# A change to a kernel

A Trainium2 kernel in raw Bass. Each change is traced through the code before it is run; then its result is given, and at the end why.

## The inputs

The reference program's inputs, by name, type and shape:

~~~text
x: float32 [4, 512, 128]
ctx_1024: float32 [4, 154, 128]
mask_BxS2_ff1: float32 [4, 154]
mask_Bx1xSxS2_ff0: float32 [4, 1, 512, 154]
L0_xattn_wq: float32 [128, 128]
L0_xattn_wk: float32 [128, 128]
L0_xattn_wv: float32 [128, 128]
L0_xattn_wo: float32 [128, 128]
L0_xattn_bo: float32 [128]
L0_xattn_ln_gamma: float32 [128]
L0_xattn_ln_beta: float32 [128]
L1_xattn_sa_wq: float32 [128, 128]
L1_xattn_sa_bq: float32 [128]
L1_xattn_sa_wk: float32 [128, 128]
L1_xattn_sa_bk: float32 [128]
L1_xattn_sa_wv: float32 [128, 128]
L1_xattn_sa_bv: float32 [128]
L1_xattn_sa_wo: float32 [128, 128]
L1_xattn_sa_bo: float32 [128]
L1_xattn_ca_wq: float32 [128, 128]
L1_xattn_ca_bq: float32 [128]
L1_xattn_ca_wk: float32 [128, 128]
L1_xattn_ca_bk: float32 [128]
L1_xattn_ca_wv: float32 [128, 128]
L1_xattn_ca_bv: float32 [128]
L1_xattn_ca_wo: float32 [128, 128]
L1_xattn_ca_bo: float32 [128]
L1_xattn_ln1_g: float32 [128]
L1_xattn_ln1_b: float32 [128]
L1_xattn_ln2_g: float32 [128]
L1_xattn_ln2_b: float32 [128]
L1_xattn_ln3_g: float32 [128]
L1_xattn_ln3_b: float32 [128]
L1_xattn_router_w: float32 [128, 8]
L1_xattn_router_b: float32 [8]
L1_xattn_e_w1: float32 [8, 128, 512]
L1_xattn_e_b1: float32 [8, 512]
L1_xattn_e_w2: float32 [8, 512, 128]
L1_xattn_e_b2: float32 [8, 128]
L2_xattn_ln1_g: float32 [128]
L2_xattn_ln1_b: float32 [128]
L2_xattn_ln2_g: float32 [128]
L2_xattn_ln2_b: float32 [128]
L2_xattn_ln3_g: float32 [128]
L2_xattn_ln3_b: float32 [128]
L2_xattn_a1_wq: float32 [128, 128]
L2_xattn_a1_wk: float32 [128, 128]
L2_xattn_a1_wv: float32 [128, 128]
L2_xattn_a1_wo: float32 [128, 128]
L2_xattn_a1_bo: float32 [128]
L2_xattn_a2_wq: float32 [128, 128]
L2_xattn_a2_wk: float32 [128, 128]
L2_xattn_a2_wv: float32 [128, 128]
L2_xattn_a2_wo: float32 [128, 128]
L2_xattn_a2_bo: float32 [128]
L2_xattn_ff_w1: float32 [128, 1024]
L2_xattn_ff_b1: float32 [1024]
L2_xattn_ff_w2: float32 [512, 128]
L2_xattn_ff_b2: float32 [128]
L2_xattn_d_q1: float32 [1]
L2_xattn_d_k1: float32 [1]
L2_xattn_d_v1: float32 [1]
L2_xattn_d_w1: float32 [1]
L2_xattn_d_q2: float32 [1]
L2_xattn_d_k2: float32 [1]
L2_xattn_d_v2: float32 [1]
L2_xattn_d_w2: float32 [1]
L3_xattn_ln1_w: float32 [128]
L3_xattn_ln2_w: float32 [128]
L3_xattn_Wq: float32 [128, 1024]
L3_xattn_Wk: float32 [128, 256]
L3_xattn_Wv: float32 [128, 256]
L3_xattn_Wo: float32 [1024, 128]
L3_xattn_Wgate: float32 [128, 512]
L3_xattn_Wup: float32 [128, 512]
L3_xattn_Wdown: float32 [512, 128]
~~~

## The kernel

This version passes the check below. Parts that the changes do not touch are left out, as marked.

~~~python
import concourse.bass as bass
import numpy as np
from concourse import mybir
from contextlib import ExitStack
B, TOKENS, CTX, D = 4, 512, 154, 128
P = 128
HEADS, HD = 16, 8
TILES = TOKENS // P
CTX_TAIL = CTX - P
GQ_HEADS, KV_HEADS, GQ_HD = 16, 4, 64
EXPERTS, FF = 8, 512
CH = FF // P
ROUND = 1.5 * 2.0 ** 23
HALF_ROUND = 1024.0
LOWEST = -1.0e30
STEPS = HEADS * 2
COLS = ["L1_xattn_sa_bq", "L1_xattn_sa_bk", "L1_xattn_ca_bq", "L1_xattn_ca_bk",
        "L0_xattn_ln_gamma", "L0_xattn_ln_beta", "L1_xattn_ln1_g", "L1_xattn_ln1_b", "L1_xattn_ln2_g",
        "L1_xattn_ln2_b", "L2_xattn_ln1_g", "L2_xattn_ln1_b", "L2_xattn_ln2_g", "L2_xattn_ln2_b",
        "L2_xattn_ln3_g", "L2_xattn_ln3_b", "L3_xattn_ln1_w", "L3_xattn_ln2_w"]
ROWS = ["L1_xattn_sa_bv", "L1_xattn_ca_bv", "L0_xattn_bo", "L1_xattn_sa_bo", "L1_xattn_ca_bo", "L2_xattn_a1_bo", "L2_xattn_a2_bo", "L2_xattn_ff_b2",
        "L0_xattn_ln_gamma", "L0_xattn_ln_beta", "L1_xattn_ln1_g", "L1_xattn_ln1_b", "L1_xattn_ln2_g",
        "L1_xattn_ln2_b", "L1_xattn_ln3_g", "L1_xattn_ln3_b"]
STEPS_SIZES = ["L2_xattn_d_q1", "L2_xattn_d_k1", "L2_xattn_d_v1", "L2_xattn_d_w1",
               "L2_xattn_d_q2", "L2_xattn_d_k2", "L2_xattn_d_v2", "L2_xattn_d_w2"]
class Attention:
    def __init__(self, index, name, cross, bias=False, masked=False, quant=0, causal=False, grouped=False):
        self.index, self.name, self.cross, self.bias, self.masked = index, name, cross, bias, masked
        self.quant, self.causal, self.grouped = quant, causal, grouped
        self.base = index * STEPS
        self.hT = (1, 2, 3, 5, 6, 8)[index]
        self.quant_base = (index - 3) * STEPS
        self.exact = index < 3
        self.lag = 3 if quant else 2
        if self.exact:
            self.steps = [(p, h) for h in range(HEADS) for p in range(2)]
        else:
            self.steps = [(p, h) for p in range(2) for h in range(HEADS)]
    def keys(self, p):
        return CTX if self.cross else (2 * P * (p + 1) if self.causal else TOKENS)
    def key_tiles(self, p):
        n = self.keys(p)
        return [(k, min(P, n - k * P)) for k in range((n + P - 1) // P)]
    def chunks(self, p):
        t, per = self.key_tiles(p), (4 if self.quant else 2)
        return [t[i:i + per] for i in range(0, len(t), per)]
    def units(self):
        out = []
        for g in range(GROUPS):
            if self.cross:
                out.append((g, None, [(1, 0, 0)]))
                out += [(g, h, [(0, 0, 0)]) for h in range(4 * g, 4 * g + 4)]
            else:
                for h in range(4 * g, 4 * g + 4):
                    out += [(g, h, [(0, 0, 0)]), (g, h, [(1, P, 0), (3, 3 * P, 3 * P)]), (g, h, [(2, 2 * P, 0)])]
        return out
GROUPS = HEADS // 4
Q_TERMS = [0, 0, 1, 0, 2, 1, 1, 2]
K_TERMS = [0, 1, 0, 2, 0, 1, 2, 1]
STACK = len(Q_TERMS) * HD
ATTNS = [Attention(0, "L0", cross=True, masked=True),
         Attention(1, "L1 self", cross=False, bias=True, causal=True),
         Attention(2, "L1 cross", cross=True, bias=True),
         Attention(3, "L2 self", cross=False, quant=1),
         Attention(4, "L2 cross", cross=True, quant=2),
         Attention(5, "L3", cross=True, masked=True, grouped=True)]
UNITS = {a.index: a.units() for a in ATTNS[:3]}
UNIT_BASE = {0: 0, 1: len(UNITS[0]), 2: len(UNITS[0]) + len(UNITS[1])}
ACT_STACKS = HEADS - 2
def columns(pieces):
    k, q, at = pieces[-1]
    return at + TOKENS - q
def count_chunks():
    number, copied, n, by = {}, [], 0, {"act": 0, "dve": 0}
    for a in ATTNS[3:]:
        for i, (p, _) in enumerate(a.steps):
            number[a.index, i] = list(range(n, n + len(a.chunks(p))))
            for _ in a.chunks(p):
                who = "act" if n % 2 and not a.quant else "dve"
                by[who] += 1
                copied.append((who, by[who]))
                n += 1
    return number, copied
CHUNK, COPIED = count_chunks()
POST_NORMS = ["L0_xattn_ln_gamma", "L1_xattn_ln1_g", "L1_xattn_ln2_g", "L1_xattn_ln3_g"]
POST_BIAS = ["L0_xattn_ln_beta", "L1_xattn_ln1_b", "L1_xattn_ln2_b", "L1_xattn_ln3_b"]
HT_SCALE = {2: "L0_xattn_ln_gamma", 3: "L1_xattn_ln1_g", 4: "L1_xattn_ln2_g", 5: "L2_xattn_ln1_g",
            6: "L2_xattn_ln2_g", 7: "L2_xattn_ln3_g", 8: "L3_xattn_ln1_w", 9: "L3_xattn_ln2_w"}
HT_BIAS = {2: "L0_xattn_ln_beta", 3: "L1_xattn_ln1_b", 4: "L1_xattn_ln2_b", 5: "L2_xattn_ln1_b",
           6: "L2_xattn_ln2_b", 7: "L2_xattn_ln3_b"}
SUM_BIAS = {1: "L0_xattn_bo", 2: "L1_xattn_sa_bo", 3: "L1_xattn_ca_bo", 5: "L2_xattn_a1_bo", 6: "L2_xattn_a2_bo",
            7: "L2_xattn_ff_b2"}
def build(nc, io, out):
    fp32, bf16, fp16, u32 = mybir.dt.float32, mybir.dt.bfloat16, mybir.dt.float16, mybir.dt.uint32
    ALU, ACT, AX = mybir.AluOpType, mybir.ActivationFunctionType, mybir.AxisListType
    ctx = ExitStack()
    with ctx:
        def sb(name, shape, dt=fp32):
            return ctx.enter_context(nc.sbuf_tensor(name, shape, dt))
        def sem(name):
            return ctx.enter_context(nc.semaphore(name))
        ident = sb("ident", [P, P])
        ident_half = sb("ident_half", [P, P], fp16)
        ident_bf = sb("ident_bf", [P, P], bf16)
        causalT = sb("causalT", [P, P], bf16)
        causal = sb("causal", [P, 2 * P], bf16)
# ... lines 107 to 154 left out
        mask_add = sb("mask_add", [P, TILES, CTX])
        k4_codes = sb("k4_codes", [P, 4, TOKENS], bf16)
        gq_qT = sb("gq_qT", [P, GQ_HEADS // 2, TOKENS])
        gq_o = sb("gq_o", [P, TILES, GQ_HEADS * GQ_HD])
# ... lines 159 to 171 left out
        top_rows = gq_v[:, :, :].rearrange("p a b -> p (a b)").bitcast(bf16).rearrange("p (a q) -> p a q", a=2)
        ones = sb("ones", [P, 4, P], bf16)
        ones_tail = sb("ones_tail", [P, 4, 32], bf16)
        v_wide = sb("v_wide", [P, TILES, 2, HEADS // 2 * (P + HD)])
# ... lines 176 to 189 left out
        turn = place.rearrange("p (a q) -> p a q", a=2)
        pT = k4_codes[:, :, :].rearrange("p a b -> p (a b)").bitcast(fp32).rearrange("p (a b q) -> p a b q", a=2, b=2)
        place = gq_o[:, 2:4, :].rearrange("p a b -> p (a b)").bitcast(bf16)
        pT_codes = place[:, 0:4 * TOKENS].rearrange("p (a b q) -> p a b q", a=2, b=TILES)
# ... lines 194 to 215 left out
        score = [ctx.enter_context(nc.psum_tensor(f"score{i}", [P, 2, 512], fp32)) for i in range(2)]
        trans = [ctx.enter_context(nc.psum_tensor(f"trans{i}", [P, 512], fp32)) for i in range(2)]
        acc = ctx.enter_context(nc.psum_tensor("acc", [P, 512], fp32))
        misc = ctx.enter_context(nc.psum_tensor("misc", [P, 512], fp32))
# ... lines 220 to 222 left out
        def one_bank(i, j):
            return score[i % 2][:, 0, j * CTX:(j + 1) * CTX]
# ... lines 225 to 308 left out
        def whole(t):
            return t[tuple(slice(None) for _ in t.shape)]
        def col(name):
            n = COLS.index(name)
            return cols[:, n:n + 1]
        def row_all(name):
            return rows[:, ROWS.index(name):ROWS.index(name) + 1, :].to_broadcast([P, TILES, D])
# ... lines 316 to 318 left out
        SEQUENCE_LOADS = 10
        def load_sequence(sp, one, arrived):
            col_dram = io["mask_BxS2_ff1"][one, :].rearrange("a k -> k a")
            for dst, src in [(x[:, :, :], x_dram[one, :, :, :].rearrange("a p t d -> p (a t) d")),
                             (ctx_in[:, 0, :], io["ctx_1024"][one, 0:P, :].rearrange("a p d -> p (a d)")),
                             (ctx_in[0:CTX_TAIL, 1, :], io["ctx_1024"][one, P:CTX, :].rearrange("a p d -> p (a d)")),
                             (pad_rep[:, :],
                              io["mask_BxS2_ff1"][one, :].rearrange("a k -> (a k)").partition_broadcast(P)),
                             (mask_add[:, :, :], mask_dram[one, :, :, :].rearrange("a p t k -> p (a t) k")),
                             (pad_col[:, 0:1], col_dram[0:P, :])] +\
                            [(pad_col[32 * j:32 * j + CTX_TAIL, 1:2], col_dram[P:CTX, :]) for j in range(4)]:
                sp.dma_start(dst, src).then_inc(arrived, 16)
        with nc.Block() as once:
# ... lines 332 to 337 left out
            for a, pre in enumerate(["L0_xattn_", "L1_xattn_sa_", "L1_xattn_ca_", "L2_xattn_a1_", "L2_xattn_a2_"]):
                for n, w in enumerate(["wq", "wk", "wv", "wo"]):
                    loads.append((attn_w[a][:, n, :], io[pre + w]))
            late_loads = [(e_b2, io["L1_xattn_e_b2"]), (e_w1, io["L1_xattn_e_w1"].rearrange("e d f -> d e f")),
                          (e_w2, io["L1_xattn_e_w2"].rearrange("e (c p) d -> p e c d", p=P)),
                          (ff_w1, io["L2_xattn_ff_w1"]),
                          (ff_w2, io["L2_xattn_ff_w2"].rearrange("(c p) d -> p c d", p=P)),
                          (gq_wv, io["L3_xattn_Wv"]), (gq_wo, io["L3_xattn_Wo"].rearrange("(c p) d -> p c d", p=P)),
                          (w_gate, io["L3_xattn_Wgate"]), (w_up, io["L3_xattn_Wup"]),
                          (w_down, io["L3_xattn_Wdown"].rearrange("(c p) d -> p c d", p=P))]
            late_weights = 16 * len(late_loads)
            @once.scalar
            def _(act):
                act.wait_ge(weights_in, 16 * len(loads))
                for dst, src in late_loads:
                    act.dma_start(whole(dst), src).then_inc(late_weights_in, 16)
            @once.sync
            def _(sp):
                for dst, src in loads:
                    sp.dma_start(dst if isinstance(dst, bass.AP) else whole(dst), src).then_inc(weights_in, 16)
                sp.wait_ge(ctx_in_cleared, 1)
                load_sequence(sp, bass.ds(0, 1), first_in)
                sp.wait_ge(first_in, SEQUENCE_LOADS * 16)
            @once.gpsimd
            def _(pool):
                nc.gpsimd.memset(ones[:, :, :], 0.0)
                nc.gpsimd.memset(ctx_in[:, :, :], 0.0)
                nc.gpsimd.memset(k4_codes[:, :, :], 0.0)
                nc.gpsimd.memset(pad_col[:, :], 1.0).then_inc(ctx_in_cleared, 1)
                nc.gpsimd.memset(gq_kT[:, :, :, :], 0.0)
                nc.gpsimd.memset(k_stack_ctx[:, :, :], 0.0)
                nc.gpsimd.memset(ctxT_tail4[:, :, :], 0.0)
                nc.gpsimd.memset(top_cols[:, :, :, :, :], 0.0)
                nc.gpsimd.memset(v_wide[:, :, :, :], 0.0).then_inc(cleared, 1)
                nc.gpsimd.memset(v_tail[:, :, :], 0.0).then_inc(cleared, 1)
                nc.gpsimd.memset(ones_tail[:, :, :], 0.0).then_inc(cleared, 1)
                pool.wait_ge(cleared, 3)
                wide = v_wide[:, :, :, :].rearrange("p t g (h c) -> p (t g) h c", c=P + HD)
                nc.gpsimd.memset(wide[:, :, :, P // 2:P // 2 + HD], 1.0)
            @once.vector
            def _(dve):
                for side, terms in (("q", Q_TERMS), ("k", K_TERMS)):
                    ins = nc.vector.memset(select[side][:, :, :], 0.0)
                ins.then_inc(select_cleared, 1)
                dve.wait_ge(weights_in, 16 * len(loads))
                dve.wait_ge(select_cleared, 1)
                dve.wait_ge(cleared, 3)
                for j in range(4):
                    nc.vector.memset(ones[32 * j:32 * j + 3, j, :], 1.0)
                    nc.vector.memset(ones_tail[32 * j:32 * j + 3, j, 0:CTX_TAIL], 1.0)
                for h in range(HEADS):
                    rows_h = slice(32 * (h % 4), 32 * (h % 4) + CTX_TAIL)
                    at = P // 2 + HD * (h % (HEADS // 2))
                    nc.vector.memset(v_tail[rows_h, h // 4, at:at + HD], 1.0)
                which = logits[:, :, :].rearrange("p a b -> p (a b)")
                nc.vector.tensor_reduce(which, ident[:, :].rearrange("p (c w) -> p w c", w=32), axis=AX.X, op=ALU.add)\
                    .then_inc(select_cleared, 1)
                dve.wait_ge(select_cleared, 2)
                for side, terms in (("q", Q_TERMS), ("k", K_TERMS)):
                    for n, part in enumerate(terms):
                        for two in range(2):
                            r = slice(32 * part, 32 * part + 32)
                            dst = select[side][r, two, :].rearrange("p (s n d) -> p s n d", s=2, d=HD)[:, :, n, :]
                            nc.vector.tensor_copy(
                                dst, which[r, 16 * two:16 * two + 16].rearrange("p (s d) -> p s d", d=HD))
                nc.vector.tensor_copy(ident_half[:, :], ident[:, :])
                nc.vector.tensor_copy(ident_bf[:, :], ident[:, :])
                nc.vector.tensor_copy(causal[:, :], causal_f[:, :])
                nc.vector.tensor_copy(causalT[:, :], causalT_f[:, :])
                nc.vector.memset(minus_half[:, :], -0.5).then_inc(out_written, 16)
                nc.vector.reciprocal(inv_sizes[:, :], sizes[:, :])
                for n, name in enumerate(["L1_xattn_sa_bq", "L1_xattn_ca_bq"]):
                    nc.vector.tensor_scalar(q_bias[:, n:n + 1], col(name), float(HD) ** -0.5, None, ALU.mult)
                for n in range(2):
                    q, k, vv, w = (sizes[:, 4 * n + i:4 * n + i + 1] for i in range(4))
                    nc.vector.tensor_scalar(exp_scale[:, n:n + 1], q, k, float(HD) ** -0.5, ALU.mult, ALU.mult)
                    nc.vector.tensor_scalar(out_scale[:, n:n + 1], vv, w, None, ALU.mult)
                half = GQ_HD // 2
                wq3 = gq_wq[:, :].rearrange("p (h d) -> p h d", d=GQ_HD)
                wqr = gq_wq_rot[:, :].rearrange("p (h d) -> p h d", d=GQ_HD)
                nc.vector.tensor_scalar(wqr[:, :, 0:half], wq3[:, :, half:], -1.0, None, ALU.mult)
                nc.vector.tensor_copy(wqr[:, :, half:], wq3[:, :, 0:half])
                wk3 = gq_wk_raw[:, :].rearrange("p (h d) -> p h d", d=GQ_HD)
                for twin in range(2):
                    nc.vector.tensor_copy(gq_wk[:, :, twin, :], wk3)
                    nc.vector.tensor_scalar(gq_wk_rot[:, :, twin, 0:half], wk3[:, :, half:], -1.0, None, ALU.mult)
                    nc.vector.tensor_copy(gq_wk_rot[:, :, twin, half:], wk3[:, :, 0:half])
        def copy_chunk(copy, s, c, tiles):
            full = [k for k, m in tiles if m == P]
            if full:
                ins = copy(pT[:, s % 2, full[0]:full[-1] + 1, :],
                           trans[c % 2][:, 0:2 * P * len(full)].rearrange("p (k q) -> p k q", q=2 * P))
            if len(full) < len(tiles):
                at = 2 * P * len(full)
                ins = copy(pT[0:CTX_TAIL, s % 2, tiles[-1][0], :], trans[c % 2][0:CTX_TAIL, at:at + 2 * P])
            return ins
        with nc.Fori(0, B) as b:
          with nc.Block() as block:
            @block.sync
            def _(sp):
                for a in ATTNS[:3]:
                    for n, side in enumerate("kq"):
                        sp.wait_ge(parts_ready, 2 * a.index + n + 1)
                        m = CTX if side == "k" and a.cross else TOKENS
                        for g in range(2, GROUPS):
                            for part in range(3):
                                sp.dma_start(fours[side][32 * part:32 * part + 32, g, 0:m],
                                             parts[side][32 * g:32 * g + 32, part, 0:m]).then_inc(four_moved[g], 16)
                sp.wait_ge(normed_ready, 9)
                sp.wait_ge(resid_ready, 8)
                load_sequence(sp, bass.ds((b + 1) % B, 1), next_in)
                sp.wait_ge(summed, 5)
                sp.dma_start(out_dram[bass.ds(b, 1), :, :, :].rearrange("a p t d -> p (a t) d"), y[:, :, :])\
                    .then_inc(out_written, 16)
                sp.wait_ge(next_in, SEQUENCE_LOADS * 16)
            @block.tensor
            def _(pe):
                def raise_tiles(src):
                    for t in range(TILES):
                        ins = nc.tensor.transpose(misc[:, t * P:(t + 1) * P], src[:, t, :], ident[:, :])
                    return ins
                def keep_clock(n):
                    for _ in range(n):
                        nc.tensor.matmul(trans[1][:, :], ident_bf[:, :], k4_codes[:, 0, :], start=True, stop=True)
                def raise_context(src, bank):
                    nc.tensor.transpose(bank[:, 0:P], src[:, 0, :], ident[:, :])
                    return nc.tensor.transpose(bank[:, P:CTX], src[0:CTX_TAIL, 1, :], ident[0:CTX_TAIL, 0:CTX_TAIL])
                def raise_normed(n):
                    pe.wait_ge(normed_ready, n)
                    raise_tiles(normed).then_inc(normedT_raised, 1)
                def project(a):
                    w = attn_w[a.index]
                    kv, n = (ctxT, CTX) if a.cross else (hT, TOKENS)
                    pe.wait_ge(hT_ready, a.hT)
                    def queries():
                        nc.tensor.matmul(misc[:, :], w[:, 0, :], hT[:, :], start=True, stop=True).then_inc(q_raised, 1)
                    if a.quant:
                        queries()
                    nc.tensor.matmul((trans[0] if a.exact else acc)[:, 0:n], w[:, 1, :], kv[:, 0:n], start=True, stop=True)\
                        .then_inc(k_raised, 1)
                    if a.exact:
                        queries()
                    if a.exact and a.cross:
                        nc.tensor.matmul(acc[:, 0:D], kv[:, 0:P], w[:, 2, :], start=True, stop=True)
                        ins = nc.tensor.matmul(acc[:, D:2 * D], ctxT_tail4[:, :, :].rearrange("p a k -> p (a k)"),
                                               w[:, 2, :], start=True, stop=True)
                    else:
                        bank = acc if a.exact else score[1][:, 1, :]
                        for k, m in a.key_tiles(1):
                            ins = nc.tensor.matmul(bank[0:m, k * D:(k + 1) * D], kv[:, k * P:k * P + m], w[:, 2, :],
                                                   start=True, stop=True)
                    ins.then_inc(v_raised, 1)
                    if a.exact:
                        keep_clock(0)
                def stack(a, n):
                    side, c, m = "kq"[n % 2], n // 2, CTX if n % 2 == 0 and a.cross else TOKENS
                    if n in (0, 4):
                        pe.wait_ge(four_ready, 2 * a.index + n // 4 + 1)
                    if n in (8, 12):
                        pe.wait_ge(four_moved[n // 4], 6 * 16 * (a.index + 1))
                    if n >= 6:
                        pe.wait_ge(stacked["act"], ACT_STACKS * a.index + n - 3)
                    bank = up_bank[n] if n < 4 else trans[n % 2]
                    nc.tensor.matmul(bank[:, 0:m], select[side][0:96, c % 2, :], fours[side][0:96, c // 2, 0:m],
                                     start=True, stop=True).then_inc(select_raised, 1)
                def scores(a, i):
                    p, h = a.steps[i]
                    n = a.keys(p)
                    if a.exact and i == 0:
                        pe.wait_ge(stacked["dve"], 2 * (a.index + 1))
                    if a.exact and i % 8 == 0:
                        pe.wait_ge(stacked["act"], ACT_STACKS * a.index + 2 + i // 2)
                    if i >= 2:
                        pe.wait_ge(top_ready if a.masked or a.exact else probs_ready, (a.base if a.masked or a.exact else a.quant_base) + i - 1)
                    for j in range(2):
                        t = 2 * p + j
                        dst = one_bank(i, j) if a.grouped else score[i % 2][:, j, 0:n]
                        if a.grouped:
                            q, k = gq_qT[:, h // 2, :], gq_kT[:, h % 2, h // (GQ_HEADS // KV_HEADS), :]
                        elif a.exact:
                            r = STACK * (h % 2)
                            q, k = q_stack[r:r + STACK, h // 2, :], (k_stack_ctx if a.cross else k_stack)[r:r + STACK, h // 2, :]
                        else:
                            r = 32 * (h // 4)
                            q, k = qT_codes[r:r + 32, :], k4_codes[r:r + 32, h % 4, :]
                        ins = nc.tensor.matmul(dst, q[:, t * P:(t + 1) * P], k[:, 0:n], start=True, stop=not a.causal)
                        if a.causal:
                            hidden = 2 * P if j == 0 else P
                            ins = nc.tensor.matmul(score[i % 2][:, j, n - hidden:n], ident_bf[:, :],
                                                   causal[:, 0:hidden], start=False, stop=True)
                    ins.then_inc(scores_ready, 1)
                def raise_tops(a, g):
                    pe.wait_ge(top_split, GROUPS * a.index + g + 1)
                    if g:
                        pe.wait_ge(top_rows_ready, GROUPS * a.index + g)
                    for t in range(TILES):
                        ins = nc.tensor.transpose(misc[:, :].bitcast(bf16)[:, t * P:(t + 1) * P],
                                                  top_cols[:, g % 2, t, :, :].rearrange("p j c -> p (j c)"),
                                                  ident_bf[:, :])
                    ins.then_inc(top_raised, 1)
                def scores_transposed(a, u):
# ... lines 539 to 544 left out
                    if u == 0 or UNITS[a.index][u - 1][0] != g:
                        pe.wait_ge(top_rows_ready, GROUPS * a.index + g + 1)
                    bank = trans[u % 2]
                    for k, q0, c0 in pieces:
                        n = TOKENS - q0
                        for j in (range(4) if head is None else [head % 4]):
# ... lines 551 to 555 left out
                            else:
                                dst = bank[:, c0:c0 + n]
                                keys = (k_stack_ctx if a.cross else k_stack)[r:r + STACK, h // 2, k * P:(k + 1) * P]
                                one = ones[:, j, :]
                            nc.tensor.matmul(dst, keys, q_stack[r:r + STACK, h // 2, q0:TOKENS], start=True, stop=False)
                            if a.causal:
                                nc.tensor.matmul(bank[:, c0:c0 + P], ident_bf[:, :], causalT[:, :],
                                                 start=False, stop=False)
                            ins = nc.tensor.matmul(dst, one, top_rows[:, g % 2, q0:TOKENS],
                                                   start=False, stop=True)
                    ins.then_inc(scoresT_ready, 1)
                def weigh_transposed(a, u):
# ... lines 568 to 608 left out
                def transposes(a, i):
# ... lines 610 to 614 left out
                    for c, tiles in zip(CHUNK[a.index, i], a.chunks(p)):
# ... lines 616 to 618 left out
                        for slot, (k, m) in enumerate(tiles):
                            for j in range(2):
                                at = slice((2 * slot + j) * P, (2 * slot + j + 1) * P)
                                if a.quant:
                                    ins = nc.tensor.transpose(trans[c % 2][:, :].bitcast(fp16)[0:m, at],
                                                              codes[:, i % 2, j, k * P:k * P + m], ident_half[:, :])
                                else:
                                    ins = nc.tensor.transpose(trans[c % 2][0:m, at],
                                                              probs[:, i % 2, j, k * P:k * P + m], ident[:, :])
                        ins.then_inc(chunk_raised, 1)
# ... lines 629 to 648 left out
                def grouped_out(s):
                    k = s // 2
                    pe.wait_ge(o_step_ready, s + 1)
                    if k:
                        pe.wait_ge(oT_ready, 2 + k)
                    p, c = k // 8, k % 8
                    for j in range(2):
                        ins = nc.tensor.transpose(out_bank[:, j * P:(j + 1) * P],
                                                  gq_o[:, 2 * p + j, c * P:(c + 1) * P], ident[:, :])
                    ins.then_inc(oT_raised, 1)
                    if k:
                        grouped_wo(k - 1)
                def grouped_wo(k):
                    p, c = k // 8, k % 8
                    pe.wait_ge(oT_ready, 2 + k + 1)
                    for j in range(2):
                        ins = nc.tensor.matmul(wo_bank[:, (2 * p + j) * D:(2 * p + j + 1) * D],
                                               gq_oT[:, c, (2 * p + j) * P:(2 * p + j + 1) * P], gq_wo[:, c, :],
                                               start=(k == 0 and j == 0), stop=(k == GQ_HEADS - 1 and j == 1))
                    if k == GQ_HEADS - 1:
                        ins.then_inc(wo_ready, 1)
                def attend(a):
                    if a.grouped:
                        pe.wait_ge(gq_q_ready, GQ_HEADS // 2)
                    else:
                        pe.wait_ge(q_ready, a.index - 2)
                    pe.wait_ge(k_ready, a.index - 2)
                    pe.wait_ge(v_ready, a.index - 2)
                    for i in range(STEPS + a.lag + (4 if a.grouped else 1)):
                        if i < STEPS:
                            scores(a, i)
                        if 0 <= i - a.lag < STEPS:
                            transposes(a, i - a.lag)
                        if a.lag < i <= STEPS + a.lag:
                            weigh(a, i - a.lag - 1)
                        if a.grouped and i >= a.lag + 4 and (i - a.lag) % 2:
                            grouped_out(i - a.lag - 4)
                def project_out(a):
                    if a.exact:
                        keep_clock(0)
                    else:
                        pe.wait_ge(o_ready, a.index - 2)
                        raise_tiles(o).then_inc(oT_raised, 1)
                        pe.wait_ge(oT_ready, a.index - 2)
                    for t in range(TILES):
                        if a.exact:
                            pe.wait_ge(halves_ready, 5 * a.index + 2 + t)
                        ins = nc.tensor.matmul(acc_t[:, t, :], oT[:, t * P:(t + 1) * P], attn_w[a.index][:, 3, :],
                                               start=True, stop=True)
                    ins.then_inc(wo_ready, 1)
                    keep_clock(0)
                def ups(w, c, bank):
                    return nc.tensor.matmul(bank, w[:, c * P:(c + 1) * P], hT[:, :], start=True, stop=True)
                def downs(bank, h, w):
                    for t in range(TILES):
                        for c in range(CH):
                            ins = nc.tensor.matmul(bank[:, t * D:(t + 1) * D], h[:, c, t * P:(t + 1) * P], w[:, c, :],
                                                   start=(c == 0), stop=(c == CH - 1))
                    return ins
                def experts():
                    pe.wait_ge(late_weights_in, late_weights)
                    pe.wait_ge(hT_ready, 4)
                    for t in range(TILES):
                        ins = nc.tensor.matmul(misc[:, t * EXPERTS:(t + 1) * EXPERTS], hT[:, t * P:(t + 1) * P],
                                               router_w[:, :], start=True, stop=True)
                    ins.then_inc(logits_raised, 1)
                    def up(e):
                        for c in range(CH):
                            n = e * CH + c
                            if n >= 4:
                                pe.wait_ge(up_done, n - 3)
                            ups(e_w1[:, e, :], c, up_bank[n % 4]).then_inc(up_raised, 1)
                    def down(e):
                        pe.wait_ge(up_done, (e + 1) * CH)
                        if e >= 2:
                            pe.wait_ge(down_added, e - 1)
                        downs(trans[e % 2], ff_h[:, e % 2, :, :], e_w2[:, e, :, :]).then_inc(down_raised, 1)
                    up(0)
                    for e in range(EXPERTS):
# ... lines 728 to 735 left out
                        if e == 3:
                            pe.wait_ge(combineT_ready, 1)
                            for t in range(TILES):
                                ins = nc.tensor.matmul(acc_t[:, t, :], combineT[:, t * P:(t + 1) * P], e_b2[:, :],
                                                       start=True, stop=True)
                            ins.then_inc(b2_raised, 1)
                        if e == 5:
# ... lines 743 to 745 left out
                def feed_forward(n, w_g, w_u, w_d):
                    for c in range(CH):
                        if c >= 2:
                            pe.wait_ge(gate_ready, n * CH + c - 1)
                        ups(w_g, c, score[0][:, c % 2, :]).then_inc(gate_raised, 1)
                        if c >= 2:
                            pe.wait_ge(ff_h_ready, n * CH + c - 1)
                        ups(w_u, c, score[1][:, c % 2, :]).then_inc(ff_up_raised, 1)
                    pe.wait_ge(ff_h_ready, (n + 1) * CH)
                    downs(trans[0], ff_h[:, 0, :, :], w_d).then_inc(ff_down_raised, 1)
                def grouped_project():
                    pe.wait_ge(hT_ready, 8)
                    pe.wait_ge(ctx_nT_ready, 1)
                    for g in range(KV_HEADS):
                        at = slice((g % 2) * CTX, (g % 2 + 1) * CTX)
                        wk = gq_wk[:, g, :, :].rearrange("p a d -> p (a d)")
                        wr = gq_wk_rot[:, g, :, :].rearrange("p a d -> p (a d)")
                        nc.tensor.matmul((acc if g // 2 else misc)[:, at], wk, ctx_nT[:, :], start=True, stop=True)
                        ins = nc.tensor.matmul(trans[g // 2][:, at], wr, ctx_nT[:, :], start=True, stop=True)
                    ins.then_inc(k_raised, 1)
                    for k, m in ((0, P), (1, CTX_TAIL)):
                        ins = nc.tensor.matmul(score[1][0:m, 1, k * KV_HEADS * GQ_HD:(k + 1) * KV_HEADS * GQ_HD],
                                               ctx_nT[:, k * P:k * P + m], gq_wv[:, :], start=True, stop=True)
                    ins.then_inc(v_raised, 1)
                    for c in range(GQ_HEADS // 2):
# ... lines 771 to 774 left out
                        at = slice(c * P, (c + 1) * P)
                        nc.tensor.matmul(score[0][:, c % 2, :], gq_wq[:, at], hT[:, :], start=True, stop=True)
                        nc.tensor.matmul(score[1][:, c % 2, :], gq_wq_rot[:, at], hT[:, :], start=True, stop=True)\
                            .then_inc(gq_q_raised, 1)
                raise_context(ctx_in, trans[0]).then_inc(ctxT_raised, 1)
                raise_tiles(x).then_inc(normedT_raised, 1)
                pe.wait_ge(ctxT_ready, 1)
# ... lines 782 to 803 left out
            def _(act):
                def features(n):
                    act.wait_ge(normedT_raised, n)
                    if n == 1:
                        ins = nc.scalar.copy(hT[:, :], misc[:, :])
                    elif n in HT_BIAS:
                        ins = nc.scalar.activation(hT[:, :], misc[:, :], ACT.Identity, bias=col(HT_BIAS[n]),
                                                   scale=col(HT_SCALE[n]))
                    else:
                        ins = nc.scalar.activation(hT[:, :], misc[:, :], ACT.Copy, scale=col(HT_SCALE[n]))
                    ins.then_inc(hT_ready, 1)
                def cast_queries(a):
                    act.wait_ge(q_raised, a.index + 1)
                    for dst in (qT, parts["q"][:, 0, :]):
                        if a.bias:
                            ins = nc.scalar.activation(dst, misc[:, :], ACT.Identity, scale=float(HD) ** -0.5,
                                                       bias=q_bias[:, a.index - 1:a.index])
                        else:
                            ins = nc.scalar.activation(dst, misc[:, :], ACT.Copy, scale=float(HD) ** -0.5)
                    ins.then_inc(q_cast, 1)
                def copy_stacks(a):
                    m = CTX if a.cross else TOKENS
                    for n in range(HEADS):
                        if n in (1, 3):
                            continue
                        act.wait_ge(select_raised, a.index * HEADS + n + 1)
                        bank = up_bank[n] if n < 4 else trans[n % 2]
                        if n % 2:
                            ins = nc.scalar.copy(q_stack[:, n // 2, :], bank[:, :])
                        else:
                            ins = nc.scalar.copy((k_stack_ctx if a.cross else k_stack)[:, n // 2, 0:m], bank[:, 0:m])
                        ins.then_inc(stacked["act"], 1)
                def attend_exact(a):
                    units = UNITS[a.index]
                    half = len(units) // 2
                    def copy_acc(n):
                        act.wait_ge(weighed, UNIT_BASE[a.index] + half * (n + 1))
                        if n:
                            act.wait_ge(halves_ready, 5 * a.index + 1)
                        nc.scalar.copy(acc_sb[:, :], acc[:, :]).then_inc(acc_copied, 1)
                    def copy_tops(g):
                        act.wait_ge(top_raised, GROUPS * a.index + g + 1)
                        nc.scalar.copy(top_rows[:, g % 2, :], misc[:, :].bitcast(bf16)[:, 0:TOKENS])\
                            .then_inc(top_rows_ready, 1)
                    copy_tops(0)
                    for u, (g, head, pieces) in enumerate(units):
# ... lines 850 to 855 left out
                        bias = pad_col_add[:, (head is None):(head is None) + 1] if a.index == 0 else 0.0
                        nc.scalar.activation(expT[:, u % 3, 0:n], trans[u % 2][:, 0:n], ACT.Exp, bias=bias)\
                            .then_inc(expT_ready, 1)
                        if g + 1 < GROUPS and u + 2 < len(units) and units[u + 2][0] != g and units[u + 1][0] == g:
# ... lines 860 to 915 left out
                def gates(n, func):
                    for c in range(CH):
                        act.wait_ge(gate_raised, n * CH + c + 1)
                        if c >= 2:
                            act.wait_ge(ff_h_ready, n * CH + c - 1)
                        bias = ffb_cols[:, CH + c:CH + c + 1] if n == 0 else 0.0
                        nc.scalar.activation(ff_g[:, c % 2, :], score[0][:, c % 2, :], func, bias=bias)\
                            .then_inc(gate_ready, 1)
                def outputs(a):
                    act.wait_ge(oT_raised, a.index - 2)
                    nc.scalar.copy(oT[:, :], misc[:, :]).then_inc(oT_ready, 1)
                act.wait_ge(ctxT_raised, 1)
                nc.scalar.copy(ctxT_tail4[:, :, 0:CTX_TAIL],
                               trans[0][:, P:CTX].unsqueeze(1).to_broadcast([P, 4, CTX_TAIL]))
                nc.scalar.copy(ctxT[:, :], trans[0][:, 0:CTX]).then_inc(ctxT_ready, 1)
                features(1)
                for a in ATTNS[:3]:
# ... lines 933 to 951 left out
            def _(dve):
                order = [0]
                def then(ins):
                    order[0] += 1
                    ins.then_inc(dve_order, 1)
                    dve.wait_ge(dve_order, order[0])
# ... lines 958 to 981 left out
                def spread_values(a, dst, src, at):
                    if a.bias:
                        r = slice(dst.start_partition(), dst.start_partition() + dst.shape[0])
                        bv = rows[r, ROWS.index(("L1_xattn_sa_bv", "L1_xattn_ca_bv")[a.index - 1]), at:at + src.free_size()]
                        if len(src.shape) == 3:
                            bv = bv.rearrange("p (h d) -> p h d", d=HD)
                        ins = nc.vector.tensor_tensor(dst, src, bv, ALU.add)
                    else:
                        ins = nc.vector.tensor_copy(dst, src)
                    ins.then_inc(v_spread, 1)
                def project(a):
                    n = CTX if a.cross else TOKENS
                    if a.quant:
                        dve.wait_ge(q_raised, a.index + 1)
                        s = 4 * (a.quant - 1)
                        def rounded(dst, src, size, m=P):
                            then(nc.vector.tensor_scalar(dst, src, inv_sizes[0:m, s + size:s + size + 1], ROUND,
                                                         ALU.mult, ALU.add))
                            then(nc.vector.tensor_scalar(dst, dst, ROUND - 128.0, ROUND + 127.0, ALU.max, ALU.min))
# ... lines 1001 to 1004 left out
                        for j in range(4):
                            ins = nc.vector.tensor_scalar(k4_codes[:, j, 0:n], kf[:, 0:n], -ROUND,
                                                          head_mask[:, j:j + 1], ALU.add, ALU.mult)
                        ins.then_inc(k_ready, 1)
# ... lines 1009 to 1015 left out
                    def split(side, n):
                        src, p3 = {"q": qT, "k": kf}[side], parts[side]
                        then(nc.vector.tensor_tensor(src[:, 0:n], src[:, 0:n], p3[:, 0, 0:n], ALU.subtract))
                        then(nc.vector.tensor_copy(p3[:, 1, 0:n], src[:, 0:n]))
                        nc.vector.tensor_tensor(p3[:, 2, 0:n], src[:, 0:n], p3[:, 1, 0:n], ALU.subtract)\
                            .then_inc(parts_ready, 1)
                    dve.wait_ge(k_raised, a.index + 1)
                    if a.index == 0:
                        nc.vector.tensor_scalar(pad_add[:, :], pad_rep[:, :], -1.0, 1.0e10, ALU.add, ALU.mult)
                        nc.vector.tensor_scalar(pad_col_add[:, :], pad_col[:, :], -1.0, 1.0e10, ALU.add, ALU.mult)
                        for dst in (kf[:, 0:n], parts["k"][:, 0, 0:n]):
                            ins = nc.vector.tensor_tensor(dst, trans[0][:, 0:n], pad_rep[:, :], ALU.mult)
                    else:
                        bias = col(("L1_xattn_sa_bk", "L1_xattn_ca_bk")[a.index - 1])
                        for dst in (kf[:, 0:n], parts["k"][:, 0, 0:n]):
                            ins = nc.vector.tensor_scalar(dst, trans[0][:, 0:n], bias, None, ALU.add)
                    then(ins)
                    split("k", n)
# ... lines 1034 to 1058 left out
                def split_tops(a, g):
                    tops = minus_top[:, :].rearrange("p (t h) -> p t h", h=HEADS)[:, :, 4 * g:4 * g + 4]
                    to = top_cols[:, g % 2, :, :, :]
                    dve.wait_ge(top_ready, a.base + 8 * (g + 1))
                    if g >= 2:
                        dve.wait_ge(top_raised, GROUPS * a.index + g - 1)
                    then(nc.vector.tensor_copy(to[:, :, :, 0], tops))
                    then(nc.vector.tensor_tensor(top_left[:, :, :], tops, to[:, :, :, 0], ALU.subtract))
                    then(nc.vector.tensor_copy(to[:, :, :, 1], top_left[:, :, :]))
                    nc.vector.tensor_tensor(to[:, :, :, 2], top_left[:, :, :], to[:, :, :, 1], ALU.subtract)\
                        .then_inc(top_split, 1)
                def divide_sums(a, n, piece, of):
                    at = slice(piece * TOKENS // of, (piece + 1) * TOKENS // of)
                    dve.wait_ge(acc_copied, 2 * a.index + n + 1)
                    then(nc.vector.reciprocal(inv_sum[:, at], acc_sb[P // 2:P, at]))
                    ins = nc.vector.tensor_tensor(oT[n * P // 2:(n + 1) * P // 2, at], acc_sb[0:P // 2, at],
                                                  inv_sum[:, at], ALU.mult)
                    if n or piece == of - 1:
                        ins.then_inc(halves_ready, 1)
                def attend_exact(a):
                    for g in range(GROUPS):
                        for i in range(8):
                            top(a, 8 * g + i)
                            if g == 3 and i % 2:
                                divide_sums(a, 0, i // 2, 4)
                        split_tops(a, g)
                        if g == 0:
                            values(a)
                    for t in range(TILES):
                        divide_sums(a, 1, t, TILES)
                def top(a, i):
# ... lines 1090 to 1107 left out
                    elif a.quant:
                        nc.vector.tensor_reduce(raw, score[i % 2][:, :, 0:n], axis=AX.X, op=ALU.max, negate=True)\
                            .then_inc(top_found, 1)
                        return
                    else:
                        ins = nc.vector.tensor_reduce(dst, score[i % 2][:, :, 0:n], axis=AX.X, op=ALU.max, negate=True)
                    ins.then_inc(top_ready, 1)
                def invert(a, i):
                    p, h = a.steps[i]
                    two = slice(2 * p, 2 * p + 2)
                    t, v_ = (z[:, :].rearrange("p (t h) -> p t h", h=HEADS)[:, two, h] for z in (total, inv_total))
                    dve.wait_ge(probs_ready, a.quant_base + i + 1)
                    if a.cross:
                        then(nc.vector.tensor_scalar(t, t, sizes[:, 7:8], None, ALU.mult))
                    nc.vector.reciprocal(v_, t).then_inc(inv_ready, 1)
                def grouped_step(a, i):
                    p, h = a.steps[i]
                    two = slice(2 * p, 2 * p + 2)
                    dve.wait_ge(pv_ready, a.quant_base + i + 1)
                    t, v_ = (z[:, :].rearrange("p (t h) -> p t h", h=HEADS)[:, two, h] for z in (total, inv_total))
                    then(nc.vector.reciprocal(v_, t))
                    bank = (misc if i % 2 else acc)[:, 0:2 * GQ_HD].rearrange("p (j d) -> p j d", j=2)
                    for j in range(2):
                        at = (2 * p + j) * HEADS + h
                        ins = nc.vector.tensor_scalar(gq_o[:, 2 * p + j, h * GQ_HD:(h + 1) * GQ_HD], bank[:, j, :],
                                                      inv_total[:, at:at + 1], None, ALU.mult)
                    ins.then_inc(o_step_ready, 1)
# ... lines 1135 to 1161 left out
                def copy_codes(s, c, tiles):
                    bank = trans[c % 2][:, :].bitcast(fp16)
                    full = [k for k, m in tiles if m == P]
                    ins = nc.vector.tensor_scalar(pT_codes[:, s % 2, full[0]:full[-1] + 1, :],
                                                  bank[:, 0:2 * P * len(full)].rearrange("p (k q) -> p k q", q=2 * P),
                                                  -HALF_ROUND, 255.0, ALU.add, ALU.min)
                    if len(full) < len(tiles):
                        at = 2 * P * len(full)
                        ins = nc.vector.tensor_scalar(pT_codes[0:CTX_TAIL, s % 2, tiles[-1][0], :],
                                                      bank[0:CTX_TAIL, at:at + 2 * P], -HALF_ROUND, 255.0,
                                                      ALU.add, ALU.min)
                    return ins
                def add_up(n, src):
                    dve.wait_ge(resid_ready, n)
                    if n == 1:
                        dve.wait_ge(out_written, (b + 1) * 16)
                    dst = x if 4 <= n <= 7 else y
                    return nc.vector.tensor_tensor(dst[:, :, :], src, resid[:, :, :], ALU.add)
                def sublayer(a):
                    project(a)
                    (attend_exact if a.exact else attend)(a)
                    dve.wait_ge(wo_ready, a.index + 1)
# ... lines 1184 to 1233 left out
                for e in range(EXPERTS):
# ... lines 1235 to 1237 left out
                    for t in range(TILES):
                        ins = nc.vector.scalar_tensor_tensor(
                            out=y[:, t, :], in0=trans[e % 2][:, t * D:(t + 1) * D], scalar=combine[:, t, e:e + 1],
                            in1=(y if e else x)[:, t, :], op0=ALU.mult, op1=ALU.add)
                    ins.then_inc(down_added, 1)
# ... lines 1243 to 1253 left out
                def feed_forward(n):
# ... lines 1255 to 1265 left out
                    dve.wait_ge(ff_down_raised, n + 1)
                down_t = trans[0][:, :].rearrange("p (t d) -> p t d", t=TILES)
                feed_forward(0)
                add_up(6, down_t).then_inc(summed, 1)
# ... lines 1270 to 1272 left out
                for g in range(KV_HEADS // 2):
                    two = [z[:, 0:2 * CTX].rearrange("p (g k) -> p g k", g=2)
                           for z in (acc if g else misc, trans[g])]
                    dst, tmp = turn[:, :, 0:CTX], turn[:, :, CTX:2 * CTX]
                    cs, sn = (rope_q[:, n:n + 1, 0:CTX].to_broadcast([P, 2, CTX]) for n in range(2))
# ... lines 1278 to 1301 left out
                add_up(8, down_t).then_inc(summed, 1)
            @block.gpsimd
            def _(pool):
                order = [0]
                def then(ins):
                    order[0] += 1
                    ins.then_inc(pool_order, 1)
                    pool.wait_ge(pool_order, order[0])
                def flat(z):
                    return z[:, :, :]
                def deviations(n):
                    pool.wait_ge(stats_ready, n)
                    nc.gpsimd.tensor_tensor(rstd[:, :], spread[:, :], minus_half[:, :], ALU.pow).then_inc(rstd_ready, 1)
                def post_norm(n):
                    pool.wait_ge(normed_ready, n)
                    then(nc.gpsimd.tensor_tensor(x[:, :, :], normed[:, :, :], row_all(POST_NORMS[n - 1]), ALU.mult))
                    nc.gpsimd.tensor_tensor(x[:, :, :], x[:, :, :], row_all(POST_BIAS[n - 1]), ALU.add)\
                        .then_inc(x_ready, 1)
                    pool.wait_ge(x_ready, n)
                def residual(bias):
                    if bias is None:
                        ins = nc.gpsimd.tensor_copy(resid[:, :, :], x[:, :, :])
                    else:
                        ins = nc.gpsimd.tensor_tensor(resid[:, :, :], x[:, :, :], row_all(bias), ALU.add)
                    ins.then_inc(resid_ready, 1)
                def quantise(a):
                    def heads(z, i):
                        p, h = a.steps[i]
                        return z[:, :].rearrange("p (t h) -> p t h", h=HEADS)[:, 2 * p:2 * p + 2, h]
                    def scale_top(i):
                        pool.wait_ge(top_found, a.quant_base + i + 1)
                        nc.gpsimd.tensor_scalar(heads(minus_top, i), heads(top_score, i),
                                                exp_scale[:, a.quant - 1:a.quant], None, ALU.mult).then_inc(top_ready, 1)
# ... lines 1335 to 1360 left out
                pool.wait_ge(ctx_stats, 1)
                nc.gpsimd.tensor_tensor(rstd[:, 0:2], spread[:, 0:2], minus_half[:, 0:2], ALU.pow).then_inc(ctx_rstd, 1)
                deviations(4)
                post_norm(4)
# ... lines 1365 to 1388 left out
            def _(sp):
                sp.wait_ge(out_written, 16 * (B + 1))
def constants():
# ... lines 1392 to 1397 left out
    c["expert_no"] = np.tile(np.arange(EXPERTS, dtype=np.float32), (P, 1))
    inv_freq = (np.float32(1.0) / np.float32(10000.0) ** (np.arange(0, GQ_HD, 2, dtype=np.float32) / np.float32(GQ_HD)))
    angle = (np.arange(TOKENS, dtype=np.float32)[:, None] * inv_freq[None, :].astype(np.float32)).astype(np.float64)
    angle = np.tile(angle, (1, P // (GQ_HD // 2))).T
# ... lines 1402 to 1404 left out
def kernel(**inputs):
# ... lines 1406 to 1417 left out
    io = {n: nc.dram_tensor("in_" + n, z.shape, mybir.dt.from_np(z.dtype), kind="ExternalInput").ap() for n, z in arrays.items()}
    out = nc.dram_tensor("out", (B, TOKENS, D), mybir.dt.float32, kind="ExternalOutput").ap()
# ... lines 1420 to 1422 left out
~~~

## The check

Each version is built for the chip and then run in the instruction-level simulator with its race detector on. The run must end, and the outputs must be finite and agree with the reference within bounds. A version can fail by a data race, a semaphore race, a deadlock, NaN or inf, wrong values, a read of memory that it has not written, or a refusal by the build. The simulator fills memory that was never written with NaN and refuses most reads of bytes that still belong to an earlier tile.

## Change 1, to the kernel above

~~~diff
--- before.py
+++ after.py
@@ -488,7 +488,7 @@
                                                    start=True, stop=True)
                     ins.then_inc(v_raised, 1)
                     if a.exact:
-                        keep_clock(0)
+                        keep_clock(16)
                 def stack(a, n):
                     side, c, m = "kq"[n % 2], n // 2, CTX if n % 2 == 0 and a.cross else TOKENS
                     if n in (0, 4):
@@ -685,7 +685,7 @@
                             grouped_out(i - a.lag - 4)
                 def project_out(a):
                     if a.exact:
-                        keep_clock(0)
+                        keep_clock(16)
                     else:
                         pe.wait_ge(o_ready, a.index - 2)
                         raise_tiles(o).then_inc(oT_raised, 1)
@@ -696,7 +696,7 @@
                         ins = nc.tensor.matmul(acc_t[:, t, :], oT[:, t * P:(t + 1) * P], attn_w[a.index][:, 3, :],
                                                start=True, stop=True)
                     ins.then_inc(wo_ready, 1)
-                    keep_clock(0)
+                    keep_clock(16)
                 def ups(w, c, bank):
                     return nc.tensor.matmul(bank, w[:, c * P:(c + 1) * P], hT[:, :], start=True, stop=True)
                 def downs(bank, h, w):
~~~

### Trace

1. Hunks.
- Hunk 1, `project`, `if a.exact`: `keep_clock(0)` becomes 16. This adds 16 matmuls after the value projection for a = 0, 1, 2. Each writes all of `trans[1][:, :]` and reads `ident_bf` and `k4_codes[:, 0, :]`.
- Hunk 2, `project_out`, exact arm: 16 of the same before the `halves_ready` waits.
- Hunk 3, end of `project_out`, exact or not: 16 of the same after `wo_ready`.
- No semaphore is incremented or awaited by the new matmuls.

2. Operand legality. The stationary is [128,128] bf16 and the moving operand is [128,512] bf16. The output is [128,512] fp32, 2048 bytes, exactly one bank. `start=True, stop=True` gives each its own group. Legal.

3. Hunk 1, bank `trans[1]`. Could another engine still read it? The key projection goes to `trans[0]`, values to `acc`, queries to `misc`. For a=0 the earlier writes of the iteration shown are to `trans[0]` and `misc`. The next printed TensorE writer of `trans[1]` is `stack` with n=5 (`bank = up_bank[n] if n < 4 else trans[n % 2]`), on the same queue with `start=True`. The Trainium skill's TensorE page states that matmuls start and complete in program order, so `select_raised` for n=5 also comes after the 16 fillers. ACT's copy of n=5 reads the right data.

4. Hunk 2, bank `trans[1]`. The last ACT reader is `nc.scalar.activation(expT[:, u % 3, 0:n], trans[u % 2][:, 0:n], ...)`. L0 and L1 cross have 20 units each and L1 self has 48, so the last units (19, 47) use `trans[1]`. Is that read over? `halves_ready` at 5a+2 needs `acc_copied` 2a+2, which needs `weighed` at UNIT_BASE + all units, so every weighing sits on TensorE before that wait. Each weighing consumes `expT` of its unit, written by that very ACT read. The wait itself is inside `weigh_transposed`, left out; the passing data flow requires the exponential to exist first. No conflict is visible.

5. Hunk 3, banks. For a=3 and 4 the `trans[1]` reader is `copy_codes`, consumed by weighing before `o_ready`. For a=2 the experts follow, and `downs(trans[e % 2], ...)` writes `trans[1]` with `start=(c == 0)`, on the same queue. This closes by TensorE order.

6. Moving operand, writers. `k4_codes` is written by the gpsimd memset in `once`, by DVE in the quantised `project`, and by `copy_chunk` through the alias `pT = k4_codes[...].bitcast(fp32)`.
- Never written? `memset(k4_codes[:, :, :], 0.0)` runs in the `once` block, before the loop. It closes.
- Race with DVE's codes for a=3 or 4? The printed lines derive them from `kf`; the lines that fill `kf` there are left out, but they depend on the key projection, which TensorE issues after the fillers. Likewise the `pT` copies depend on `chunk_raised`, later still. No race is visible.

7. Moving operand, values. b=0: for a=0..2 the content is zeros; after L2 self and L2 cross it is integer codes masked by `head_mask`, with columns beyond 154 left from self. All finite.

8. b=1, a=0: what lies there? `k4_codes` is 4×512 bf16 = 4096 bytes per partition. `pT` views it as [2,2,256] fp32, so `pT[:, 0, 0, :]` is 1024 bytes, exactly `k4_codes[:, 0, :]`. L3 steps with s even write it for key tile 0 via `pT[:, s % 2, full[0]:full[-1] + 1, :]`, all 128 partitions, last at s=30. The memset is outside `Fori`, and quantised `project` rewrites the codes only at a=3. So the fillers of b=1 read fp32 probabilities as pairs of bf16.

9. Are such halves finite? The upper half is an ordinary truncated value. The lower half is 16 arbitrary mantissa bits, and its exponent field (8 bits) is all ones about once in 256. There are 128×256 = 32768 low halves, so around 128 are expected to be NaN or inf. The product with `ident_bf` spreads it: 0×NaN and 0×inf are NaN, so a whole column of `trans[1]` becomes NaN.

10. Does the NaN reach an output? `stack` n=5 overwrites 512 columns with `start=True` before ACT reads, and later transposed scores open with `start=True`. No printed consumer takes the filler result. Thus the output would stay right; the NaN appears on the way, in matmul operands and results, from b=1 onward.

11. Weighing. Order and banks likely close by TensorE's in-order completion and the data flow of steps 4 and 5. The one surviving fault is the read of `k4_codes` as bf16 after `pT` filled it with fp32: NaN from the second sequence on, at the first filler of `project(ATTNS[0])`. If only outputs were examined the version would pass; a simulator that watches for non-finite values in operands or results would stop there. The forecast is NaN on the way, with passing the serious alternative.

Verdict before the run: it produces NaN or inf (chance of passing: 42 in 100).

### Result

The version produced NaN or inf.

~~~text
NonfiniteError: k4_codes has 126 nan elements, 0.1922607421875%
~~~

## Trying a fix

Steps 8 and 9 found this: 126 of the 128×512 bf16 elements of `k4_codes[:, 0, :]` is 0.19226 percent, close to the predicted 128. The repair tried here gives `keep_clock` a constant, always finite operand; `ones`, printed as written only in `once`, is 512 wide when flattened.

~~~diff
--- before.py
+++ after.py
@@ -459,5 +459,6 @@
                 def keep_clock(n):
                     for _ in range(n):
-                        nc.tensor.matmul(trans[1][:, :], ident_bf[:, :], k4_codes[:, 0, :], start=True, stop=True)
+                        nc.tensor.matmul(trans[1][:, :], ident_bf[:, :], ones[:, :, :].rearrange("p a k -> p (a k)"),
+                                         start=True, stop=True)
                 def raise_context(src, bank):
                     nc.tensor.transpose(bank[:, 0:P], src[:, 0, :], ident[:, :])
~~~

`ones` is cleared whole, then partly set to 1.0, both in `once`, and no printed line of the loop writes or aliases it. All three groups of fillers therefore read finite bf16 in every sequence, and their shape is unchanged. The remaining risk is a race on `trans[1]`, chiefly at the second hunk, whose ordering rests on a left-out wait in `weigh_transposed`. Steps 4 and 5 make that unlikely. Chance of passing: 90 in 100.

The patched version passed the check.

The run confirms that the operand was the fault: with `ones` the check passes, in the simulator and not on a chip. The patch cures the read and gives up nothing, since all three hunks keep their 16 fillers; no run tested one hunk alone. Broadcasting `ident_bf` would be another constant source; a clear of `k4_codes` after L3 in each trip would have to come after L3's last reads of `pT`. Neither was run. The forecast's guess at the left-out wait was marked as such.

## Why change 1 failed

A buffer is finite for a reader only if its last writer left it so in that reader's dtype. The rule comes from the code's own alias and the message. `keep_clock(0)` protected these lines, since it issued no read.

Only the checker objects, as far as the printed lines show: `trans[1]` is rewritten with `start=True` before use, and the Trainium skill's PSUM page says such a matmul overwrites.

The trace in hindsight. The forecast was right, by the real cause. Steps 8 and 9 decided it. One clause of step 8 is false as worded: the quantised arm of `project` (`if a.quant:`) rewrites the codes at a=4 as well as at a=3, as step 7 implies. What step 8 needs, that nothing printed rewrites them before a=3 in a trip, holds. Step 4 leaned on the left-out `weigh_transposed`, and step 6 on left-out lines filling `kf`; both said so. Step 5 leaned on left-out lines too, for the quantised weighing and for what raises `o_ready`, and did not say so. The result settles step 11's doubt: the simulator does object to a non-finite operand even where, as step 10 found, no printed consumer takes the product. The patched version keeps all the fillers into `trans[1]`, so its pass agrees with steps 3 to 5 on that bank, in the simulator only.

To carry over. When dummy work reads an existing buffer, check every alias of those bytes, with its dtype, across loop trips: a clear placed before the loop covers only the reads that come before the first overwrite.
